# A change to a kernel

A Trainium2 kernel in raw Bass. Each change is traced through the code before it is run; then its result is given, and at the end why.

## The inputs

From the reference program:

~~~python
kernel_name = 'mk_flamingo_gated_d1_seqx_r2_c6c78f'
~~~

The reference program's inputs, by name, type and shape:

~~~text
x: float32 [8, 512, 512]
ctx_1024: float32 [8, 512, 512]
g_xattn: float32 [1]
g_ffn: float32 [1]
L0_xattn_Wq: float32 [512, 512]
L0_xattn_Wk: float32 [512, 512]
L0_xattn_Wv: float32 [512, 512]
L0_xattn_Wo: float32 [512, 512]
L0_xattn_bo: float32 [512]
L0_ffn_gate_w: float32 [512, 8]
L0_ffn_Wu: float32 [8, 512, 128]
L0_ffn_Wv: float32 [8, 512, 128]
L0_ffn_Wo: float32 [8, 128, 512]
~~~

## The kernel

This version passes the check below. Parts that the changes do not touch are left out, as marked.

~~~python
import concourse.bass as bass
from concourse import mybir
from contextlib import ExitStack
F32 = mybir.dt.float32
F16 = mybir.dt.float16
U32 = mybir.dt.uint32
ALU = mybir.AluOpType
ACT = mybir.ActivationFunctionType
AXX = mybir.AxisListType.X
P = 128
XS = 16.0
WS = 256.0
# ... lines 13 to 25 left out
def layernorm_factors(pool, link, stats, work, cst, rs, nb, n):
# ... lines 27 to 29 left out
    pool.tensor_tensor(d, col(1), col(4), ALU.subtract)
    pool.tensor_tensor(s, col(1), col(4), ALU.add)
    link(pool.tensor_tensor(m2, col(2), col(5), ALU.add))
    pool.tensor_tensor(a, d, d, ALU.mult)
    pool.tensor_scalar(m2, m2, 1.0 / n, EPS, ALU.mult, ALU.add)
    link(pool.tensor_scalar(s, s, -0.5, None, ALU.mult))
    link(pool.tensor_tensor(a, a, quarter, ALU.mult))
    link(pool.tensor_tensor(v, a, m2, ALU.add))
    link(pool.tensor_tensor(y, v, neg_half, ALU.pow))
    link(pool.tensor_tensor(rs, y, scale, ALU.mult))
    return pool.tensor_tensor(nb, s, rs, ALU.mult)
def bank_uses(B, TT):
    steps = 4 * B
    names = [(n, t) for t in range(TT) for n in "xc"] + [("v", t) for t in range(TT)]
    names += [(n, g) for g in (-2, -1) for n in "qk"]
    def side(g):
        b, j = divmod(g, 4)
        tiles = (4 * (b + 1) + 2 * (j % 2), 4 * (b + 1) + 2 * (j % 2) + 1)
        if b == B - 1:
            return [], []
        return tuple([("x", t), ("c", t)] if j < 2 else [("v", t)] for t in tiles)
    for g in range(steps):
        b, j = divmod(g, 4)
        if g < steps - 2:
# ... lines 54 to 61 stand in the diff
        names += first
        if j == 1 and b >= 2:
            names.append(("ranks", b - 2))
        if b:
            names.append(("out", g - 4))
        names += second
    for g in range(steps, steps + 6):
        if g < steps + 4:
            names += [("oT", g - 4), ("out", g - 4)]
        names.append(("logits", g - 6))
        if g % 4 == 1:
            names.append(("ranks", g // 4 - 2))
    return names
def layer(nc, x, ctx_in, g1, wq, wk, wv, wo, bo, g2, gate_w, wu, wvf, wof, out, C):
    B, S, D = x.shape
    E, _, R = wu.shape
    HD = 64
    KC = D // P
    TT = S // P
    K = 2
    TK = TT * K
    PAIRS = D // P
    HB = 2 * PAIRS
    TILES = B * TT
    SC2 = XS * XS
    SHIFT = 44.0
    QS = 1.0 / WS
    UR = 2 * P
    ROWS = B * S
# ... lines 91 to 104 stand in the diff
    hi_uses = {name: k for k, name in enumerate(n for n in uses if n[0] in ("x", "c", "v", "q", "k", "oT"))}
    ctx = ExitStack()
    with ctx:
        sb = lambda name, shape, dt=F32: ctx.enter_context(nc.sbuf_tensor(name, shape, dt))
        ps = lambda name, shape, dt=F32: ctx.enter_context(nc.psum_tensor(name, shape, dt))
        sem = lambda name: ctx.enter_context(nc.semaphore(name))
        W = {n: (sb(f"w{n}_hi", [P, KC, D], F16), sb(f"w{n}_lo", [P, KC, D], F16)) for n in "qkvo"}
        tiles = sb("tiles", [P, 12 * KC * S], F16)
# ... lines 113 to 121 left out
        xn = sb("xn", [P, 2, D])
        native = {n: (sb(f"{n}_hi", [P, S], F16), sb(f"{n}_lo", [P, S], F16)) for n in "qk"}
        heads = sb("heads", [P, 4 * 8 * S], F16)
        K1, K2, Q1, Q2 = (heads[:, k * 8 * S:(k + 1) * 8 * S].rearrange("p (s h n) -> p s h n", s=4, h=2)
                          for k in range(4))
        V = sb("V", [P, 2, TT, HB, 2 * HD + 1], F16)
        P32 = sb("P32", [P, TT, S])
        Ph = sb("Ph", [P, 2, TT, S], F16)
        Pl = sb("Pl", [P, 2, TT, S], F16)
        O = [sb(f"O{r}", [P, TT, D]) for r in range(2)]
        oT = (sb("oT_hi", [P, KC, P], F16), sb("oT_lo", [P, KC, P], F16))
        second = sb("second_norm", [P, RING * ROW + 4 * D + 2 * D + 4 * D], F16)
# ... lines 134 to 140 stand in the diff
        x2T = take(4 * D).rearrange("p (k a c n) -> p k a c n", k=2, a=2, c=KC)
        f_slot = [second[:, 0:8 * D], second[:, 8 * D:16 * D],
                  O[1][:].rearrange("p t d -> p (t d)").bitcast(F16)]
        f_raw = [z[:, 0:4 * D].bitcast(F32) for z in f_slot]
        f_split = [z[:, 4 * D:8 * D].rearrange("p (a n) -> p a n", a=2) for z in f_slot]
        tgbo = sb("tgbo", [P, D])
        gate = sb("gate1", [P, 3])
        gate2 = sb("gate2", [P, 3])
# ... lines 149 to 157 left out
        mrow = sb("mrow", [2 * TT, P], F16)
        rec = sb("rec", [P, 2, TT])
        g_stage = sb("gate_w_stage", [P, KC, E])
        Wg = (sb("fg_hi", [P, KC, E], F16), sb("fg_lo", [P, KC, E], F16))
        lg = sb("lg", [P, TT, E])
        top = sb("top", [P, TT, 8])
        idx = sb("idx", [P, TT, 8], U32)
        idf = sb("idf", [P, TT, K])
# ... lines 166 to 168 left out
        w12 = sb("w12", [P, TT, K])
        chosen = sb("chosen", [P, TT, K, E])
        both = sb("both", [P, TT, E], F16)
        rk = sb("rank_counts", [P, TT + 1, E])
        rank = sb("rank", [P, TT, E])
        place = sb("place", [P, TT, K, E])
# ... lines 175 to 185 stand in the diff
        wsel = sb("unit_weights", [P, 4, K])
        wu_s = sb("unit_scales", [P, 2, K])
        spare_h = Ph[:].rearrange("p h t s -> p (h t s)").bitcast(F32)
        at = Count()
        take = lambda n: spare_h[:, at.take(n):at.value]
        ue, unit_expert, unit_off = take(UNITS), take(UNITS).bitcast(U32), take(UNITS).bitcast(U32)
# ... lines 192 to 195 left out
        ucmp = p32[:, E * BE:E * BE + UNITS * E].rearrange("p (u e) -> p u e", e=E)
        ucmp2 = p32[:, E * BE + UNITS * E:E * BE + 2 * UNITS * E].rearrange("p (u e) -> p u e", e=E)
        spare = p32[:, E * BE + 2 * UNITS * E:4 * S]
        th, s32 = spare[:, 0:UR], spare[:, UR:2 * UR]
# ... lines 200 to 206 stand in the diff
        ST = ps("ST", [P, 2, S])
        MX = ps("MX", [P, 2, S])
        PV = ps("PV", [P, 2, 4, P])
        G = ps("G", [P, 2, S])
        U, Vp = MX[:, 0, 0:UR], MX[:, 1, 0:UR]
        Y = [[ST[:, k, :] for k in range(K)], [PV[:, k].rearrange("p a c -> p (a c)") for k in range(K)]]
        turned_f = [G[:, a, :].bitcast(F16) for a in range(2)]
# ... lines 214 to 233 left out
        filled = sem("general_bank_filled")
        hi_done = sem("hi_part_written")
        evacuated = sem("general_bank_evacuated")
# ... lines 237 to 253 left out
        xn2_ready = sem("xn2_written")
        row_split = sem("xn2_row_split")
        x2_turned = [sem(f"xn2_turned{k}") for k in range(2)]
        gw_ld = sem("gate_w_loaded")
        gw_hi = sem("gate_w_hi_written")
        gw_ready = sem("gate_w_ready")
        tanh2_done = sem("f_gate_tanh_done")
# ... lines 261 to 269 stand in the diff
        fw_hi = sem("f_weight_hi_written")
        fw_lo = sem("f_weight_lo_written")
        fw_st = [sem(f"f_weights_stored{k}") for k in range(3)]
        fw_back = {n: sem(f"f{n}_split_loaded") for n in "uvo"}
# ... lines 274 to 285 left out
        STEPS = B * 4
# ... lines 287 to 289 left out
        def spans(w):
            slots = [(TT * w + t) % RING for t in range(TT)]
            cut = slots.index(0) if 0 in slots[1:] else 0
# ... lines 293 to 298 left out
        def _(sp):
# ... lines 300 to 302 left out
            def arrange(g):
                s, _ = slot_and_use(g + 2)
                for n, (one, two) in (("q", (Q1, Q2)), ("k", (K1, K2))):
                    sp.wait_ge(evacuated, use[n, g] + 1)
# ... lines 307 to 319 left out
            def load_residual(n):
                k = n % 2
                since(sp, x2_st[k], n // 2 * 16)
                since(sp, xn2_ready, 2 * (n - 1))
                sp.dma_start(X2[:, k, :], xt[n // TT, n % TT]).then_inc(x2_ld[k], 16)
            def store_x2(n):
                k = n % 2
                sp.wait_ge(evacuated, use["out", n] + 1)
                sp.dma_start(out_t[n], X2[:, k, :]).then_inc(x2_st[k], 16)
            def turn(n):
                k = n % 2
                sp.wait_ge(row_split, n + 1)
# ... lines 332 to 338 stand in the diff
                since(sp, fw_st[k], i // 3 * 16)
                if i == 2:
                    sp.wait_ge(w_ready, 3)
                dst = f_raw[k].rearrange("p (c r) -> p c r", r=R if n != "o" else D)
                src = {"u": wu, "v": wvf}[n].rearrange("e d r -> (e d) r")[e * D:(e + 2) * D] if n != "o" \
# ... lines 344 to 356 left out
            sp.dma_start(tgbo[:], bo.rearrange("(a n) -> a n", a=1).to_broadcast([P, D])).then_inc(const_ld, 16)
            sp.dma_start(gate[:, 0:1], g1.rearrange("(a n) -> a n", a=1).to_broadcast([P, 1])).then_inc(const_ld, 16)
            sp.dma_start(gate2[:, 0:1], g2.rearrange("(a n) -> a n", a=1).to_broadcast([P, 1])).then_inc(const_ld, 16)
            sp.dma_start(g_stage[:], gate_w.rearrange("(c p) e -> p c e", p=P)).then_inc(gw_ld, 16)
            sp.wait_ge(w_ready, 1)
# ... lines 362 to 368 stand in the diff
            arrange(-1)
            max_rows(0)
            def step(b, j):
                g = 4 * b + j
# ... lines 373 to 390 left out
                if g >= 5:
                    turn(g - 5)
                if j == 2 and b < B - 2:
                    for t in range(TT):
# ... lines 395 to 406 stand in the diff
                    for n in "uv":
                        sp.wait_ge(fw_st[0], len(PIECES) // 3 * 16)
                        sp.wait_ge(fw_st[1], len(PIECES) // 3 * 16)
                        sp.wait_ge(fw_st[2], len(PIECES) // 3 * 16)
                        load_split(n)
                if g == STEPS - 2:
                    sp.wait_ge(filled, use["k", STEPS - 3] + 1)
                    load_split("o")
            for b in range(B):
                for j in range(4):
                    step(b, j)
            for g in range(STEPS, STEPS + 5):
                if g < STEPS + 4:
                    load_residual(g - 4)
                turn(g - 5)
# ... lines 422 to 428 stand in the diff
                    sp.wait_ge(scattered[r][h], B // 2 * 2 * K * 16)
            def unit_rows(s):
                r = s % XG
                if s >= XG:
# ... lines 433 to 435 left out
                first = sp.value_load(unit_off[0:1, s:s + 1], min_val=0, max_val=E * REGION - UR)
                sp.dma_start(xg_words[:, r], table[bass.ds(first, UR), :].rearrange("(p k) c -> p k c", k=K)) \
# ... lines 438 to 444 left out
        def _(pool):
            links, holds = Count(0), Count(0)
            def link(ins):
                ins.then_inc(pool_chain, 1)
                pool.wait_ge(pool_chain, links.take() + 1)
            def hold():
                since(pool, held, holds.value)
                nc.gpsimd.tensor_tensor(junk[:], C["ones32"][:, 0:1], C["ones32"][:, 0:1], ALU.mult).then_inc(held, 1)
                holds.take()
            def factors(b):
                pool.wait_ge(stats_ready, (b + 1) * TT)
                layernorm_factors(nc.gpsimd, link, stats, work, C["ln"], rs[:], nb[:], D).then_inc(ln_ready, 1)
            def factors2(n):
# ... lines 458 to 460 left out
                link(nc.gpsimd.tensor_scalar(v, mv[:, k, 1:2], EPS, None, ALU.add))
                link(nc.gpsimd.tensor_tensor(y, v, C["ln"][:, 1, 0:1], ALU.pow))
                link(nc.gpsimd.tensor_scalar(r_, y, XS, None, ALU.mult))
                nc.gpsimd.tensor_scalar(b_, mv[:, k, 0:1], r_, -1.0, ALU.mult, ALU.mult).then_inc(ln2_ready, 1)
            def add_bias(n):
                k = n % 2
                pool.wait_ge(x2_ld[k], (n // 2 + 1) * 16)
# ... lines 468 to 475 stand in the diff
                for t in (2 * h, 2 * h + 1):
                    for k in range(K):
                        c = t * K + k
# ... lines 479 to 484 stand in the diff
            nc.gpsimd.memset(V[:, :, :, :, HD:HD + 1], 1.0).then_inc(init_done, 1)
            nc.gpsimd.memset(Pl[:], 0.0).then_inc(zero_ready, 1)
            pool.wait_ge(xn_ready, TT)
            factors(1)
            pool.wait_ge(tanh_done, 1)
            nc.gpsimd.tensor_scalar(tgbo[:], tgbo[:], gate[:, 1:2], None, ALU.mult).then_inc(tgbo_ready, 1)
            pool.wait_ge(tgbo_ready, 1)
            pool.wait_ge(prefix_st, 16)
            def step(b, j):
# ... lines 494 to 498 left out
                for hh in range(2):
                    hd = b * HB + 2 * j + hh
                    for c in (2, 3):
                        pool.wait_ge(ph_ready, hd * 4 + c + 1)
                        nc.gpsimd.tensor_tensor(Pl[:, hh, c, :], P32[:, c, :], Ph[:, hh, c, :],
                                                ALU.subtract).then_inc(pl_pool, 1)
                    if hh == 0:
                        if g >= 5:
# ... lines 507 to 512 stand in the diff
                for j in range(4):
                    step(b, j)
            for g in range(STEPS, STEPS + 7):
# ... lines 516 to 523 left out
                    scatter(g // 4 - 2, 1)
            for r in range(2):
                pool.wait_ge(x2_st[r], TILES // 2 * 16)
            def unit(s):
# ... lines 528 to 534 stand in the diff
                pool.wait_ge(y_taken, K * (s + 1))
                if s:
                    pool.wait_ge(added[(s - 1) % 2], ((s - 1) // 2 + 1) * 2 * 16)
                for k in range(K):
                    nc.gpsimd.indirect_dma_start(out_rows, bass.IndirectOffsetOnAxis(ids[:, s % 2, k:k + 1], 0),
                                                 y_sb[:, s % 2, k, :], None, compute_op=ALU.add) \
# ... lines 541 to 544 left out
        def _(act):
            def bank(name):
                return G[:, use[name] % 2, :]
            def hi_part(name, dst, scale):
                act.wait_ge(filled, use[name] + 1)
                src = bank(name)
# ... lines 551 to 553 left out
            def normalise(n):
                t = n % TT
                act.wait_ge(ln_ready, n // TT + 1)
                nc.scalar.activation(xn[:, t % 2, :], x_in[:, t, :], ACT.Identity,
# ... lines 558 to 577 left out
            def v_hi(n):
                act.wait_ge(filled, use["v", n] + 1)
                nc.scalar.activation(v_view(n // TT % 2, n % TT, False),
                                     bank(("v", n)).rearrange("p (h d) -> p h d", d=HD),
# ... lines 582 to 587 left out
            def normalise2(n):
                k = n % 2
                act.wait_ge(ln2_ready, n + 1)
                since(act, row_split, n)
                factor = dict(scale=ln2[:, k, 2:3], bias=ln2[:, k, 3:4])
# ... lines 593 to 599 stand in the diff
            def piece_hi(i):
                k = i % 3
                act.wait_ge(fw_ld[k], (i // 3 + 1) * 16)
                nc.scalar.activation(f_split[k][:, 0, :], f_raw[k], ACT.Copy, scale=WS).then_inc(fw_hi, 1)
# ... lines 604 to 609 left out
            nc.scalar.activation(gate2[:, 1:2], gate2[:, 0:1], ACT.Tanh).then_inc(tanh2_done, 1)
# ... lines 611 to 617 left out
            def step(b, j):
                g = 4 * b + j
                more = b < B - 1
# ... lines 621 to 654 left out
            for b in range(B):
# ... lines 656 to 667 left out
            def results(s):
# ... lines 669 to 671 left out
                for k in range(K):
                    act.wait_ge(y_filled, s * K + k + 1)
                    nc.scalar.activation(y_sb[:, r, k, :], Y[r][k], ACT.Identity,
                                         scale=wu_s[:, r, k:k + 1]).then_inc(y_taken, 1)
            unit_hi(0)
            for s in range(UNITS):
# ... lines 678 to 683 left out
                nc.scalar.activation(sT[0][:, s % 2 * UR:(s % 2 + 1) * UR], s32, ACT.Copy).then_inc(s_hi, 1)
# ... lines 685 to 688 left out
        def _(dve):
            links = Count(0)
            def link(ins):
                ins.then_inc(chain, 1)
                dve.wait_ge(chain, links.take() + 1)
            def bank(name):
                return G[:, use[name] % 2, :]
            def lo_part(name, dst, hi_view, scale):
                dve.wait_ge(hi_done, hi_uses[name] + 1)
                src = bank(name)
                if dst.shape[-1] != S:
                    src = src.rearrange("p (c n) -> p c n", c=dst.shape[1])
                nc.vector.scalar_tensor_tensor(out=dst, in0=src, scalar=scale, in1=hi_view,
                                               op0=ALU.mult, op1=ALU.subtract).then_inc(evacuated, 1)
# ... lines 703 to 710 left out
            def negate(n):
                dve.wait_ge(mx_taken, n)
                nc.vector.tensor_scalar(mneg[:], mx[:].rearrange("p h t -> p (h t)"), -1.0 / SC2, SHIFT,
                                        ALU.mult, ALU.add).then_inc(mneg_ready, 1)
# ... lines 715 to 722 left out
            def v_lo(n):
                r, t = n // TT % 2, n % TT
                dve.wait_ge(hi_done, hi_uses["v", n] + 1)
                nc.vector.scalar_tensor_tensor(
                    out=V[:, r, t, :, HD + 1:], in0=bank(("v", n)).rearrange("p (h d) -> p h d", d=HD), scalar=QS,
                    in1=V[:, r, t, :, 0:HD], op0=ALU.mult, op1=ALU.subtract).then_inc(evacuated, 1)
            def head_out(hd, r):
# ... lines 730 to 734 left out
                nc.vector.tensor_tensor(O[r][:, :, h * HD:(h + 1) * HD], PV[:, hh, :, 0:HD],
                                        rec[:, hh, :].unsqueeze(2).to_broadcast([P, TT, HD]),
                                        ALU.mult).then_inc(o_ready, 1)
            def probs_lo(hd, hh, c):
                dve.wait_ge(ph_ready, hd * 4 + c + 1)
                nc.vector.tensor_tensor(Pl[:, hh, c, :], P32[:, c, :], Ph[:, hh, c, :],
                                        ALU.subtract).then_inc(pl_vec, 1)
            def x2_rows(n):
                k = n % 2
                dve.wait_ge(filled, use["out", n] + 1)
                dve.wait_ge(xb_ready, n + 1)
                nc.vector.scalar_tensor_tensor(out=X2[:, k, :], in0=bank(("out", n)), scalar=gate[:, 2:3],
                                               in1=X2[:, k, :], op0=ALU.mult, op1=ALU.add).then_inc(evacuated, 1)
                dve.wait_ge(evacuated, use["out", n] + 1)
                link(nc.vector.bn_stats(row_stats[:], X2[:, k, :]))
                since(dve, ln2_ready, n - 1)
                nc.vector.bn_aggr(mv[:, k, :], row_stats[:]).then_inc(x2_stat, 1)
            def weight_lo(n, k):
                dve.wait_ge(w_hi, k + 1)
                nc.vector.scalar_tensor_tensor(out=W[n][1][:].rearrange("p c n -> p (c n)"),
                                               in0=stage[n][:].rearrange("p c n -> p (c n)"), scalar=WS,
                                               in1=W[n][0][:].rearrange("p c n -> p (c n)"),
                                               op0=ALU.mult, op1=ALU.subtract).then_inc(w_ready, 1)
            def piece_lo(i):
                k = i % 3
                dve.wait_ge(fw_hi, i + 1)
                nc.vector.scalar_tensor_tensor(out=f_split[k][:, 1, :], in0=f_raw[k], scalar=WS,
                                               in1=f_split[k][:, 0, :], op0=ALU.mult, op1=ALU.subtract).then_inc(fw_lo, 1)
            def take_logits(n):
                dve.wait_ge(filled, use["logits", n] + 1)
                nc.vector.tensor_scalar(lg[:, n % TT, :], bank(("logits", n))[:, 0:E], 1.0 / (XS * WS), None,
                                        ALU.mult).then_inc(evacuated, 1)
            def best_two(w):
                dve.wait_ge(evacuated, use["logits", TT * w + 3] + 1)
# ... lines 769 to 772 left out
                nc.vector.tensor_tensor(gap[:], top[:, :, 1:2].rearrange("p t o -> p (t o)"),
                                        top[:, :, 0:1].rearrange("p t o -> p (t o)"), ALU.subtract).then_inc(gap_ready, 1)
# ... lines 775 to 777 left out
                link(nc.vector.tensor_copy(idf[:], idx[:, :, 0:K]))
                link(nc.vector.tensor_tensor(chosen[:].rearrange("p t k e -> p (t k) e"),
                                             C["iota"][:].unsqueeze(1).to_broadcast([P, TK, E]),
                                             idf[:].rearrange("p t k -> p (t k)").unsqueeze(2).to_broadcast([P, TK, E]),
                                             ALU.is_equal))
                nc.vector.tensor_tensor(both[:], chosen[:, :, 0, :], chosen[:, :, 1, :], ALU.add).then_inc(both_ready, 1)
            def take_ranks(w):
                dve.wait_ge(filled, use["ranks", w] + 1)
                nc.vector.tensor_copy(rk[:].rearrange("p t e -> p (t e)"), bank(("ranks", w))[:, 0:(TT + 1) * E]) \
                    .then_inc(evacuated, 1)
            def places(w):
                dve.wait_ge(exp_ready, w + 1)
                link(nc.vector.tensor_scalar(den[:], gexp[:], 1.0, None, ALU.add))
                first, other = (w12[:, :, k:k + 1].rearrange("p t o -> p (t o)") for k in range(K))
                link(nc.vector.reciprocal(first, den[:]))
                dve.wait_ge(evacuated, use["ranks", w] + 1)
                nc.vector.tensor_tensor(other, gexp[:], first, ALU.mult)
                link(nc.vector.tensor_tensor(rank[:], rk[:, 0:TT, :], base[:].unsqueeze(1).to_broadcast([P, TT, E]),
                                             ALU.add))
                nc.vector.tensor_tensor(base[:], base[:], rk[:, TT, :], ALU.add)
                for k in range(K):
                    last = nc.vector.tensor_tensor(place[:, :, k, :], chosen[:, :, k, :], rank[:], ALU.mult)
# ... lines 800 to 824 stand in the diff
                before, block_, limit, off, over = (uw[:, k, :] for k in range(5))
                link(nc.vector.tensor_tensor(nt[:, 0, :], base[:], C["start"][:], ALU.subtract))
                nc.vector.tensor_scalar(nt[:, 1, :], nt[:, 0, :], float(-UR), None, ALU.add)
                link(nc.vector.tensor_tensor(cmp, nt[:, 0, :].unsqueeze(2).to_broadcast([P, E, BE]),
                                             C["thr"][:].unsqueeze(1).to_broadcast([P, E, BE]), ALU.is_gt))
                link(nc.vector.tensor_reduce(cum[:, 0, :], cmp, AXX, ALU.add))
                for k, d in enumerate((1, 2, 4)):
                    nc.vector.tensor_copy(cum[:, k + 1, 0:d], cum[:, k, 0:d])
                    link(nc.vector.tensor_tensor(cum[:, k + 1, d:E], cum[:, k, d:E], cum[:, k, 0:E - d], ALU.add))
                link(nc.vector.tensor_tensor(ucmp, spread_e(cum[:, 3, :]), spread_u(C["unit_no"][:]), ALU.is_le))
                nc.vector.tensor_reduce(limit, ucmp, AXX, ALU.add)
                link(nc.vector.tensor_tensor(ucmp2, ucmp, spread_e(cum[:, 0, :]), ALU.mult))
                link(nc.vector.tensor_reduce(before, ucmp2, AXX, ALU.add))
                nc.vector.tensor_scalar(ue, limit, float(E - 1), None, ALU.min)
                link(nc.vector.tensor_tensor(block_, C["unit_no"][:], before, ALU.subtract))
                link(nc.vector.tensor_tensor(over, limit, ue, ALU.subtract))
                nc.vector.tensor_copy(unit_expert, ue).then_inc(table_ready, 1)
                link(nc.vector.scalar_tensor_tensor(out=block_, in0=over, scalar=float(BE), in1=block_,
                                                    op0=ALU.mult, op1=ALU.add))
                link(nc.vector.tensor_tensor(ucmp, spread_e(C["iota"][:]), spread_u(ue), ALU.is_equal))
                nc.vector.tensor_scalar(block_, block_, float(UR), None, ALU.mult)
                link(nc.vector.tensor_tensor(ucmp2, ucmp, spread_e(nt[:, 1, :]), ALU.mult))
                link(nc.vector.tensor_reduce(limit, ucmp2, AXX, ALU.add))
                link(nc.vector.tensor_tensor(limit, limit, block_, ALU.min))
                link(nc.vector.scalar_tensor_tensor(out=off, in0=ue, scalar=float(REGION), in1=limit,
                                                    op0=ALU.mult, op1=ALU.add))
                nc.vector.tensor_scalar(unit_off, off, float(UR), None, ALU.add).then_inc(table_ready, 1)
                link(nc.vector.tensor_tensor(over, block_, limit, ALU.subtract))
                link(nc.vector.tensor_tensor(valid, C["row_no"][:].unsqueeze(1).to_broadcast([P, UNITS, K]),
                                             over.unsqueeze(2).to_broadcast([P, UNITS, K]), ALU.is_ge))
# ... lines 855 to 860 left out
            for h, row in ((0, HD), (1, 0)):
                nc.vector.memset(K2[row:row + 1, :, h, :], SC2).then_inc(init_done, 1)
            dve.wait_ge(tanh_done, 1)
            nc.vector.tensor_scalar(gate[:, 2:3], gate[:, 1:2], 1.0 / (XS * WS), None, ALU.mult).then_inc(gate_ready, 1)
# ... lines 865 to 871 stand in the diff
                                           op1=ALU.subtract).then_inc(gw_ready, 1)
            for n in range(TT):
                v_lo(n)
            for g in (-2, -1):
# ... lines 876 to 884 left out
            def step(b, j):
                g = 4 * b + j
                more = b < B - 1
# ... lines 888 to 909 left out
                    lo_part(("k", g), native["k"][1][:], native["k"][0][:], QS)
                if b == 0:
                    piece_lo(3 * j)
                if g:
# ... lines 914 to 921 stand in the diff
                    best_two(b - 2)
                if b:
                    lo_part(("oT", g - 4), oT[1][:], oT[0][:], 1.0)
                probs_lo(hd + 1, 1, 0)
# ... lines 926 to 929 left out
                if j == 3 and b < B - 2:
# ... lines 931 to 946 left out
            for b in range(B):
                for j in range(4):
                    step(b, j)
            head_out(B * HB - 1, (B - 1) % 2)
# ... lines 951 to 958 left out
                    places(g // 4 - 2)
            unit_table()
            def unit_lo(s):
                dve.wait_ge(m_filled, 2 * s + 2)
# ... lines 963 to 969 stand in the diff
                link(nc.vector.scalar_tensor_tensor(out=wsel[:, 1, :], in0=column(3), scalar=ue[:, s:s + 1], in1=column(2),
                                                    op0=ALU.not_equal, op1=ALU.mult))
                link(nc.vector.tensor_tensor(wsel[:, 2, :], wsel[:, 0, :], wsel[:, 1, :], ALU.add))
                since(dve, y_taken, (s - 1) * K)
                nc.vector.tensor_tensor(wu_s[:, s % 2, :], wsel[:, 2, :], valid[:, s, :], ALU.mult).then_inc(w_sel, 1)
            unit_lo(0)
            unit_weights(0)
            for s in range(UNITS):
                dve.wait_ge(tanh_ready, s + 1)
                nc.vector.scalar_tensor_tensor(out=th, in0=th, scalar=1.0, in1=U,
                                               op0=ALU.add, op1=ALU.mult).then_inc(a_done, 1)
# ... lines 981 to 984 left out
                nc.vector.scalar_tensor_tensor(out=s32, in0=th, scalar=XS * 0.5 / (XS * WS) ** 2,
                                               in1=Vp, op0=ALU.mult, op1=ALU.mult).then_inc(s_done, 1)
                dve.wait_ge(s_hi, s + 1)
                half = slice(s % 2 * UR, (s % 2 + 1) * UR)
                nc.vector.tensor_tensor(sT[1][:, half], s32, sT[0][:, half], ALU.subtract).then_inc(s_lo, 1)
# ... lines 990 to 992 left out
        def _(pe):
            def bank(name):
                u = use[name]
                since(pe, evacuated, u - 1)
                return G[:, u % 2, :]
            def product(out_, parts, n0=0, n1=None):
                n1 = len(parts) if n1 is None else n1
                for n in range(n0, n1):
                    a, m = parts[n]
                    last = nc.tensor.matmul(out_, a, m, start=(n == 0), stop=(n == len(parts) - 1))
                return last
            def split_parts(stat, mov):
                return [(stat(a, c), mov(m, c)) for c in range(KC) for a, m in PASSES]
            def transposes(name, src):
                g = bank(name)
                for c in range(KC):
                    last = nc.tensor.transpose(g[:, c * P:(c + 1) * P], src[:, c * P:(c + 1) * P], C["ident"][:])
                last.then_inc(filled, 1)
# ... lines 1011 to 1015 left out
            def v_tile(n):
                r, t = n // TT % 2, n % TT
                parts = split_parts(lambda a, c: cT[r][a][:, c, t * P:(t + 1) * P], lambda m, c: W["v"][m][:, c, :])
                product(bank(("v", n)), parts).then_inc(filled, 1)
# ... lines 1020 to 1035 left out
            def max_transpose(g):
                pe.wait_ge(mneg_ready, g + 1)
                nc.tensor.transpose(MX[0:2 * TT, g % 2, 0:P], mneg[:], C["ident"][:]).then_inc(mx_filled, 1)
# ... lines 1039 to 1065 left out
            def out_project(n):
                g = bank(("out", n))
                pe.wait_ge(evacuated, use["oT", n] + 1)
                product(g, split_parts(lambda a, c: oT[a][:, c, :],
                                       lambda m, c: W["o"][m][:, c, :])).then_inc(filled, 1)
            def logits(n):
                g = bank(("logits", n))
                k = n % 2
                pe.wait_ge(x2_turned[k], (n // 2 + 1) * 32)
                parts = [(x2T[:, k, a, c, :], Wg[m][:, c, :]) for c in range(KC) for a, m in PASSES + ((1, 1),)]
                product(g[:, 0:E], parts).then_inc(filled, 1)
            def ranks(w):
                g = bank(("ranks", w))
                pe.wait_ge(both_ready, w + 1)
                for t in range(TT + 1):
                    for k in range(min(t + 1, TT)):
# ... lines 1082 to 1091 stand in the diff
            pe.wait_ge(evacuated, 2 * TT)
            for n in range(TT):
                v_tile(n)
            for g in (-2, -1):
                for n in "qk":
                    product(bank((n, g)), qk_parts(n, g)).then_inc(filled, 1)
# ... lines 1098 to 1103 left out
            def step(b, j):
                g = 4 * b + j
                more = b < B - 1
# ... lines 1107 to 1120 left out
                for k in range(4):
# ... lines 1122 to 1124 left out
                    if proj and k % 2 == 0:
                        dst = bank((n, g))
                        if j == 2 and k == 0:
                            pe.wait_ge(evacuated, use[n, g])
                        product(dst, parts[n], 0, 6)
                    maxima(2 * k + 1)
                    if k % 2 == 0:
                        last_head(k // 2)
                    if proj and k % 2 == 1:
                        product(dst, parts[n], 6).then_inc(filled, 1)
                scores(b, j, 4)
# ... lines 1136 to 1143 stand in the diff
                if g < STEPS - 1:
                    max_transpose(g + 1)
                scores(b, j, 5)
                if more:
# ... lines 1148 to 1160 left out
            for b in range(B):
                for j in range(4):
                    step(b, j)
            for t in range(TT):
                weighted(B * HB - 1, t)
            pe.wait_ge(o_ready, B * HB)
            for g in range(STEPS, STEPS + 6):
                if g < STEPS + 4:
                    transposes(("oT", g - 4), O[(B - 1) % 2][:, g - STEPS, :])
# ... lines 1170 to 1173 left out
            def unit_transposes(s):
                r = s % XG
                pe.wait_ge(rows_ld[r], (s // XG + 1) * 16)
                for a, taken in ((0, t_hi), (1, t_lo)):
                    since(pe, taken, s)
# ... lines 1179 to 1185 stand in the diff
                for k, (m, a, c) in enumerate(parts):
                    w = FW[n][m][:, bass.ds(e, 1), c * P:(c + 1) * P].rearrange("p o n -> p (o n)")
                    last = nc.tensor.matmul(dst, w, uT[:, s % 2, a, c * UR:(c + 1) * UR], start=k == 0,
                                            stop=k == len(parts) - 1)
                last.then_inc(done, 1)
            def down(s, e):
                pe.wait_ge(s_lo, s + 1)
                r = s % 2
                for t in range(K):
                    since(pe, y_taken, (s - 2) * K + t + 1)
                    for a, m in PASSES:
                        w = FW["o"][m][:, bass.ds(e, 1), :].rearrange("p o n -> p (o n)")
# ... lines 1198 to 1203 left out
            pe.wait_ge(evacuated, len(uses))
# ... lines 1205 to 1223 left out
def program(nc, x, ctx_1024, g_xattn, g_ffn, wq, wk, wv, wo, bo, gate_w, wu, wvf, wof, out):
    B, S, D = x.shape
    E = wu.shape[0]
    TT, UR, ROWS = S // P, 2 * P, B * S
    UNITS = ROWS * 2 // UR + E - 1
    with ExitStack() as ctx:
        sb = lambda name, shape, dt=F32: ctx.enter_context(nc.sbuf_tensor(name, shape, dt))
        written = ctx.enter_context(nc.semaphore("constants_written"))
        C = {"ident": sb("identity", [P, P]), "ident16": sb("identity16", [P, P], F16),
             "tri": sb("tri", [P, P], F16), "ones": sb("ones", [P, P], F16),
# ... lines 1234 to 1240 stand in the diff
            def _(dve):
                for k, value in enumerate(LN_CONSTANTS):
                    nc.vector.memset(C["ln"][:, k, :], value)
                nc.vector.memset(C["ones"][:], 1.0)
                dve.wait_ge(written, 3)
                nc.vector.tensor_copy(C["ident16"][:], C["ident"][:])
                nc.vector.tensor_copy(C["tri"][:], above[:])
            @block.gpsimd
            def _(pool):
                iota = lambda z, step, first, per_row: nc.gpsimd.iota(
# ... lines 1251 to 1254 left out
                nc.gpsimd.affine_select(out=C["ident"][:], in_=wide[:], compare_op=ALU.is_equal, fill=0.0, base=0,
                                        pattern=[[-1, P]], channel_multiplier=1).then_inc(written, 1)
                nc.gpsimd.affine_select(out=above[:], in_=wide[:], compare_op=ALU.is_gt, fill=0.0, base=0,
                                        pattern=[[1, P]], channel_multiplier=-1).then_inc(written, 1)
                iota(C["iota"], 1, 0, 0)
                iota(C["start"], ROWS + UR, UR, 0)
                iota(C["thr"], UR, 0, 0)
# ... lines 1262 to 1267 stand in the diff
_INS = ["x", "ctx_1024", "g_xattn", "g_ffn", "L0_xattn_Wq", "L0_xattn_Wk", "L0_xattn_Wv", "L0_xattn_Wo",
        "L0_xattn_bo", "L0_ffn_gate_w", "L0_ffn_Wu", "L0_ffn_Wv", "L0_ffn_Wo"]
def kernel(**inputs):
    import numpy as _np
# ... lines 1272 to 1276 left out
    for name in _INS:
        a = _np.ascontiguousarray(inputs[name])
        arrays[f"in_{name}_dram"] = a
        args.append(nc.dram_tensor(f"in_{name}_dram", a.shape, _mybir.dt.from_np(a.dtype), kind="ExternalInput").ap())
    out = nc.dram_tensor("out_0_dram", (8, 512, 512), _mybir.dt.float32, kind="ExternalOutput").ap()
# ... lines 1282 to 1284 left out
~~~

## The check

Each version is built for the chip and then run in the instruction-level simulator with its race detector on. The run must end, and the outputs must be finite and agree with the reference within bounds. A version can fail by a data race, a semaphore race, a deadlock, NaN or inf, wrong values, a read of memory that it has not written, or a refusal by the build. The simulator fills memory that was never written with NaN and refuses most reads of bytes that still belong to an earlier tile.

## Change 1, to the kernel above

~~~diff
--- before.py
+++ after.py
@@ -54,8 +54,6 @@
             names += [("q", g), ("k", g)]
         if g >= 6:
             names.append(("logits", g - 6))
-        if g == 10:
-            names.append(("safe", 0))
         if b:
             names.append(("oT", g - 4))
         first, second = side(g)
@@ -91,14 +89,15 @@
     REGION = UR + ROWS
     BE = ROWS // UR
     UNITS = ROWS * K // UR + E - 1
-    ROW = 2 * D + 8
+    HEAD = 8
+    ROW = HEAD + 2 * D
     RING, XG = 6, 3
     PASSES = ((0, 0), (0, 1), (1, 0))
     xt = x.rearrange("b (t p) d -> b t p d", p=P)
     ct = ctx_in.rearrange("b (t p) d -> b t p d", p=P)
     out_t = out.rearrange("b (t p) d -> (b t) p d", p=P)
     out_rows = out.rearrange("b s d -> (b s) d")
-    table = nc.dram_tensor("expert_rows", (E * REGION, ROW // 2), U32, kind="Internal").ap()
+    table = nc.dram_tensor("expert_rows", (E * REGION + P, ROW // 2), U32, kind="Internal").ap()
     fw_dram = {n: nc.dram_tensor(f"f{n}_split", (P, 2, E, D), F16, kind="Internal").ap() for n in "uvo"}
     uses = bank_uses(B, TT)
     use = {name: k for k, name in enumerate(uses)}
@@ -134,7 +133,8 @@
         at = Count()
         take = lambda n: second[:, at.take(n):at.value]
         rows = take(RING * ROW).rearrange("p (s c) -> p s c", c=ROW)
-        tail = rows[:, :, 2 * D:ROW].bitcast(F32)
+        head = rows[:, :, 0:HEAD].bitcast(F32)
+        row_part = lambda n, a: rows[:, n % RING, HEAD + a * D:HEAD + (a + 1) * D]
         row_words = rows.bitcast(U32)
         X2 = take(4 * D).bitcast(F32).rearrange("p (k d) -> p k d", k=2)
         xn2 = take(2 * D).bitcast(F32)
@@ -175,11 +175,10 @@
         pos_f = sb("pos_f", [P, TK])
         pos_st = sb("pos_staged", [P, 2, TK], U32)
         base = sb("base", [P, E])
-        first_out = sb("first_outsider", [P, TT, E])
-        outsider = sb("outsider_number", [P, TT, E], F16)
-        safe = sb("safe_rows", [P, E, K, 4])
+        out_rank = sb("outsider_rank", [P, 2, TT, E])
+        out_pos = sb("outsider_places", [P, TT, E], U32)
+        out_head = sb("outsider_heads", [P, TT, 4])
         junk = sb("junk", [P, 1])
-        junk2 = sb("junk2", [P, 1])
         nt = sb("nt", [P, 2, E])
         cum = sb("cum", [P, 4, E])
         ids = sb("row_numbers", [P, 2, K], U32)
@@ -200,7 +199,7 @@
         sT = [spare[:, (2 + a) * UR:(3 + a) * UR].bitcast(F16) for a in range(2)]
         xg = heads[:, 0:XG * K * ROW].rearrange("p (r k c) -> p r k c", r=XG, k=K)
         xg_words = xg.rearrange("p r k c -> p (r k) c").bitcast(U32).rearrange("p (r k) c -> p r k c", k=K)
-        xg_tail = xg[:, :, :, 2 * D:ROW].rearrange("p r k c -> p (r k) c").bitcast(F32)
+        xg_head = xg[:, :, :, 0:HEAD].rearrange("p r k c -> p (r k) c").bitcast(F32)
         uT = heads[:, XG * K * ROW:XG * K * ROW + 8 * D].rearrange("p (r a n) -> p r a n", r=2, a=2)
         y_sb = heads[:, XG * K * ROW + 8 * D:XG * K * ROW + 16 * D].bitcast(F32) \
             .rearrange("p (r k d) -> p r k d", r=2, k=K)
@@ -261,9 +260,8 @@
         gap_ready = sem("logit_gap_ready")
         exp_ready = sem("gap_exp_ready")
         both_ready = sem("choices_ready")
-        outsider_ready = sem("outsiders_ready")
-        safe_ready = sem("safe_rows_ready")
-        safe_st = sem("safe_rows_stored")
+        outsider_ready = sem("outsider_places_ready")
+        outsider_st = sem("outsider_numbers_stored")
         pos_ready = sem("places_ready")
         scattered = [[sem(f"rows_scattered{r}{h}") for h in range(2)] for r in range(2)]
         fw_ld = [sem(f"f_weights_loaded{k}") for k in range(3)]
@@ -332,7 +330,7 @@
                 if n >= 2:
                     sp.wait_ge(filled, use["logits", n - 2] + 1)
                 for a in range(2):
-                    sp.dma_start_transpose(x2T[:, k, a], rows[:, n % RING, a * D:(a + 1) * D]).then_inc(x2_turned[k], 16)
+                    sp.dma_start_transpose(x2T[:, k, a], row_part(n, a)).then_inc(x2_turned[k], 16)
             def load_piece(i):
                 n, e = PIECES[i]
                 k = i % 3
@@ -362,7 +360,7 @@
             sp.dma_start(stage["o"][:], wo.rearrange("(c p) n -> p c n", p=P)).then_inc(w_ld["o"], 16)
             sp.wait_ge(zero_ready, 1)
             zeros = Pl[:].rearrange("p h t s -> p (h t s)")[:, 0:K * ROW].bitcast(U32).unsqueeze(1).to_broadcast([P, E, K * ROW // 2])
-            sp.dma_start(table.rearrange("(e r) c -> e r c", e=E)[:, 0:UR].rearrange("e (p k) c -> p e (k c)", k=K),
+            sp.dma_start(table[0:E * REGION].rearrange("(e r) c -> e r c", e=E)[:, 0:UR].rearrange("e (p k) c -> p e (k c)", k=K),
                          zeros).then_inc(prefix_st, 16)
             sp.wait_ge(init_done, 2)
             arrange(-2)
@@ -395,12 +393,6 @@
                         load_tile(b + 2, t)
                 if b:
                     store_x2(g - 4)
-                if 11 <= g < 15:
-                    sp.wait_ge(safe_ready, 1)
-                    for e in (2 * (g - 11), 2 * (g - 11) + 1):
-                        row0 = e * REGION
-                        sp.dma_start(table[row0:row0 + UR, D:D + 4].rearrange("(p k) c -> p k c", k=K),
-                                     safe[:, e].bitcast(U32)).then_inc(safe_st, 16)
                 if g == STEPS - 6:
                     sp.wait_ge(filled, use["k", g - 1] + 1)
                     sp.wait_ge(filled, use["c", TILES - 1] + 1)
@@ -422,7 +414,7 @@
                 if g < STEPS + 4:
                     store_x2(g - 4)
             sp.wait_ge(table_ready, 2)
-            sp.wait_ge(safe_st, E * 16)
+            sp.wait_ge(outsider_st, E * TT * 16)
             sp.wait_ge(prefix_st, 16)
             for r in range(2):
                 for h in range(2):
@@ -468,8 +460,7 @@
                 nc.gpsimd.tensor_tensor(X2[:, k, :], X2[:, k, :], tgbo[:], ALU.add).then_inc(xb_ready, 1)
             def row_lo(n):
                 pool.wait_ge(xn2_ready, 2 * n + 2)
-                nc.gpsimd.tensor_tensor(rows[:, n % RING, D:2 * D], xn2, rows[:, n % RING, 0:D],
-                                        ALU.subtract).then_inc(row_split, 1)
+                nc.gpsimd.tensor_tensor(row_part(n, 1), xn2, row_part(n, 0), ALU.subtract).then_inc(row_split, 1)
             def scatter(w, h):
                 pool.wait_ge(pos_ready, w + 1)
                 hold()
@@ -479,6 +470,13 @@
                         nc.gpsimd.indirect_dma_start(table, bass.IndirectOffsetOnAxis(pos_st[:, w % 2, c:c + 1], 0),
                                                      row_words[:, (TT * w + t) % RING, :], None) \
                             .then_inc(scattered[w % 2][h], 16)
+            def name_outsiders(t):
+                if t == 0:
+                    pool.wait_ge(outsider_ready, 1)
+                    hold()
+                for e in range(E):
+                    nc.gpsimd.indirect_dma_start(table.rearrange("r (q w) -> (r q) w", w=4), bass.IndirectOffsetOnAxis(out_pos[:, t, e:e + 1], 0),
+                                                 out_head[:, t, :].bitcast(U32), None).then_inc(outsider_st, 16)
             nc.gpsimd.memset(K2, 0.0).then_inc(init_done, 1)
             nc.gpsimd.memset(Q2, 0.0).then_inc(init_done, 1)
             factors(0)
@@ -507,6 +505,8 @@
                             row_lo(g - 5)
                         if g >= 10 and j >= 2:
                             scatter(b - 2, j - 2)
+                        if g in (12, 13, 16, 17):
+                            name_outsiders((12, 13, 16, 17).index(g))
                 if j == 3 and b < B - 2:
                     factors(b + 2)
             for b in range(B):
@@ -528,7 +528,7 @@
                 r = s % XG
                 pool.wait_ge(rows_ld[r], (s // XG + 1) * 16)
                 since(pool, added[s % 2], s // 2 * 2 * 16)
-                ins = nc.gpsimd.tensor_copy(ids[:, s % 2, :], xg_tail[:, r * K:(r + 1) * K, 0:1].rearrange("p k o -> p (k o)"))
+                ins = nc.gpsimd.tensor_copy(ids[:, s % 2, :], xg_head[:, r * K:(r + 1) * K, 0:1].rearrange("p k o -> p (k o)"))
                 ins.then_inc(ids_ready, 1)
                 pool.wait_ge(ids_ready, s + 1)
                 hold()
@@ -593,7 +593,7 @@
                 nc.scalar.activation(xn2, X2[:, k, :], ACT.Identity, **factor).then_inc(xn2_ready, 1)
                 if n >= RING:
                     act.wait_ge(*scatters_of(n - RING))
-                nc.scalar.activation(rows[:, n % RING, 0:D], X2[:, k, :], ACT.Identity, **factor).then_inc(xn2_ready, 1)
+                nc.scalar.activation(row_part(n, 0), X2[:, k, :], ACT.Identity, **factor).then_inc(xn2_ready, 1)
             def gap_exp(w):
                 act.wait_ge(gap_ready, w + 1)
                 nc.scalar.activation(gexp[:], gap[:], ACT.Exp).then_inc(exp_ready, 1)
@@ -800,25 +800,26 @@
                 link(last)
                 link(nc.vector.tensor_reduce(pos_f[:], place[:].rearrange("p t k e -> p (t k) e"), AXX, ALU.add))
                 for s0, t0, n in spans(w):
-                    nc.vector.tensor_scalar(tail[:, s0:s0 + n, 1:1 + K], w12[:, t0:t0 + n, :], gate2[:, 2:3], None, ALU.mult)
-                    nc.vector.tensor_copy(tail[:, s0:s0 + n, 0:1].rearrange("p t o -> p (t o)"),
+                    nc.vector.tensor_scalar(head[:, s0:s0 + n, 1:1 + K], w12[:, t0:t0 + n, :], gate2[:, 2:3], None, ALU.mult)
+                    nc.vector.tensor_copy(head[:, s0:s0 + n, 0:1].rearrange("p t o -> p (t o)"),
                                           C["tokid"][:, TT * w + t0:TT * w + t0 + n])
-                    nc.vector.tensor_copy(tail[:, s0:s0 + n, 3:4], idf[:, t0:t0 + n, 0:1])
+                    nc.vector.tensor_copy(head[:, s0:s0 + n, 3:4], idf[:, t0:t0 + n, 0:1])
                 if w >= 2:
                     for h in range(2):
                         dve.wait_ge(scattered[w % 2][h], w // 2 * 2 * K * 16)
                 nc.vector.tensor_copy(pos_st[:, w % 2], pos_f[:]).then_inc(pos_ready, 1)
             def outsiders():
                 number = C["tokid"][:, 0:TT].unsqueeze(2).to_broadcast([P, TT, E])
-                link(nc.vector.tensor_tensor(first_out[:], rk[:, 0:TT, :], number, ALU.is_equal))
-                link(nc.vector.tensor_tensor(first_out[:], first_out[:], both[:], ALU.is_gt))
-                nc.vector.tensor_tensor(outsider[:], first_out[:], number, ALU.mult).then_inc(outsider_ready, 1)
-            def take_safe():
-                dve.wait_ge(filled, use["safe", 0] + 1)
-                nc.vector.tensor_copy(safe[:, :, :, 0], bank(("safe", 0))[:, 0:E].unsqueeze(2).to_broadcast([P, E, K])) \
-                    .then_inc(evacuated, 1)
-                dve.wait_ge(evacuated, use["safe", 0] + 1)
-                nc.vector.tensor_copy(junk2[:], safe[:, 0, 0, 0:1]).then_inc(safe_ready, 1)
+                spare_row, list_row = C["spare_row"][:, 0:1], C["start"][:].unsqueeze(1).to_broadcast([P, TT, E])
+                before, good = out_rank[:, 0], out_rank[:, 1]
+                nc.vector.tensor_copy(out_head[:, :, 0:1].rearrange("p t o -> p (t o)"), C["tokid"][:, 0:TT])
+                link(nc.vector.tensor_tensor(before, number, rk[:, 0:TT, :], ALU.subtract))
+                link(nc.vector.tensor_scalar(good, before, float(UR), None, ALU.is_lt))
+                link(nc.vector.tensor_tensor(good, good, both[:], ALU.is_gt))
+                link(nc.vector.tensor_tensor(before, before, list_row, ALU.add))
+                link(nc.vector.tensor_scalar(before, before, spare_row, float(-UR), ALU.subtract, ALU.add))
+                link(nc.vector.tensor_tensor(before, before, good, ALU.mult))
+                nc.vector.tensor_scalar(out_pos[:], before, spare_row, float(ROW // 8), ALU.add, ALU.mult).then_inc(outsider_ready, 1)
             def unit_table():
                 spread_e = lambda z: z.unsqueeze(1).to_broadcast([P, UNITS, E])
                 spread_u = lambda z: z.unsqueeze(2).to_broadcast([P, UNITS, E])
@@ -865,7 +866,7 @@
             dve.wait_ge(tanh2_done, 1)
             nc.vector.tensor_scalar(gate2[:, 2:3], gate2[:, 1:2], 1.0 / (XS * WS), None, ALU.mult).then_inc(gate_ready, 1)
             nc.vector.tensor_copy(base[:], C["start"][:]).then_inc(gate_ready, 1)
-            nc.vector.memset(safe[:], 0.0)
+            nc.vector.memset(out_head[:], 0.0)
             dve.wait_ge(gate_ready, 3)
             dve.wait_ge(gw_hi, 1)
             nc.vector.scalar_tensor_tensor(out=Wg[1][:], in0=g_stage[:], scalar=WS, in1=Wg[0][:], op0=ALU.mult,
@@ -914,8 +915,6 @@
                     head_out(hd - 1, (hd - 1) // HB % 2)
                 if g >= 6:
                     take_logits(g - 6)
-                if g == 10:
-                    take_safe()
                 if nmax:
                     max_rows(mxn + 8, odd)
                 if j == 1 and b >= 2:
@@ -963,7 +962,7 @@
                 nc.vector.tensor_copy(uT[:, s % 2, 1, :], turned_f[1]).then_inc(t_lo, 1)
             def unit_weights(s):
                 r = s % XG
-                column = lambda i: xg_tail[:, r * K:(r + 1) * K, i:i + 1].rearrange("p k o -> p (k o)")
+                column = lambda i: xg_head[:, r * K:(r + 1) * K, i:i + 1].rearrange("p k o -> p (k o)")
                 dve.wait_ge(rows_ld[r], (s // XG + 1) * 16)
                 nc.vector.scalar_tensor_tensor(out=wsel[:, 0, :], in0=column(3), scalar=ue[:, s:s + 1], in1=column(1),
                                                op0=ALU.is_equal, op1=ALU.mult)
@@ -1082,10 +1081,6 @@
                         last = nc.tensor.matmul(g[:, t * E:(t + 1) * E], C["tri"][:] if k == t else C["ones"][:],
                                                 both[:, k, :], start=k == 0, stop=k == min(t, TT - 1))
                 last.then_inc(filled, 1)
-            def safe_rows():
-                g = bank(("safe", 0))
-                pe.wait_ge(outsider_ready, 1)
-                product(g[:, 0:E], [(C["ones"][:], outsider[:, t, :]) for t in range(TT)]).then_inc(filled, 1)
             for n in range(TT):
                 token_tile(n)
             pe.wait_ge(w_ready, 3)
@@ -1136,8 +1131,6 @@
                 last_head(2, 3)
                 if g >= 6:
                     logits(g - 6)
-                if g == 10:
-                    safe_rows()
                 if b:
                     pe.wait_ge(o_ready, b * HB)
                     transposes(("oT", g - 4), O[(b - 1) % 2][:, j, :])
@@ -1179,7 +1172,7 @@
                     for c in range(KC):
                         for k in range(K):
                             last = nc.tensor.transpose(turned_f[a][:, c * UR + k * P:c * UR + (k + 1) * P],
-                                                       xg[:, r, k, a * D + c * P:a * D + (c + 1) * P], C["ident16"][:])
+                                                       xg[:, r, k, HEAD + a * D + c * P:HEAD + a * D + (c + 1) * P], C["ident16"][:])
                     last.then_inc(m_filled, 1)
             def up(n, dst, e, s, done):
                 parts = [(m, a, c) for c in range(KC) for m, a in PASSES]
@@ -1234,7 +1227,8 @@
              "ones32": sb("ones32", [P, 1]), "ln": sb("ln_constants", [P, len(LN_CONSTANTS), TT]),
              "iota": sb("expert_numbers", [P, E]), "start": sb("list_starts", [P, E]),
              "thr": sb("block_starts", [P, ROWS // UR]), "unit_no": sb("unit_numbers", [P, UNITS]),
-             "tokid": sb("token_numbers", [P, B * TT]), "row_no": sb("window_row_numbers", [P, 2])}
+             "tokid": sb("token_numbers", [P, B * TT]), "row_no": sb("window_row_numbers", [P, 2]),
+             "spare_row": sb("spare_table_row", [P, 1])}
         with nc.sbuf_tensor("wide_ones", [P, P], F32) as wide, nc.sbuf_tensor("above", [P, P], F32) as above, \
                 nc.Block() as block:
             @block.vector
@@ -1262,6 +1256,7 @@
                 iota(C["unit_no"], 1, 0, 0)
                 iota(C["tokid"], P, 0, 1)
                 iota(C["row_no"], 1, 0, 2)
+                iota(C["spare_row"], 1, E * (ROWS + UR), 1)
                 nc.gpsimd.memset(C["ones32"][:], 1.0)
                 pool.wait_ge(written, 3)
         layer(nc, x, ctx_1024, g_xattn, wq, wk, wv, wo, bo, g_ffn, gate_w, wu, wvf, wof, out, C)
~~~

### Trace

1. Hunks in order.
 - `bank_uses` loses `("safe", 0)` at g == 10.
 - `ROW = HEAD + 2 * D`, and `table` gains P rows.
 - `tail` becomes `head`, and `row_part` is new.
 - `first_out`, `outsider`, `safe` and `junk2` are replaced by `out_rank`, `out_pos` and `out_head`.
 - `xg_tail` becomes `xg_head`.
 - Semaphores `safe_ready` and `safe_st` go, and `outsider_st` comes.
 - `turn` and `row_lo` use `row_part`, and the prefix fill is cut to `table[0:E * REGION]`.
 - The SP stores of `safe` go, and SP waits `outsider_st` for E*TT*16.
 - Pool gains `name_outsiders` at g 12, 13, 16 and 17, and reads ids from `xg_head`.
 - ACT writes `row_part(n, 0)`, and `places` writes `head`.
 - `outsiders` is rewritten, and `take_safe` and `safe_rows` go.
 - A memset covers `out_head`, and transposes add HEAD.
 - `C["spare_row"]` is new.

2. Sizes. D = 512, E = 8, TT = 4, K = 2, UR = 256, ROWS = 4096 and REGION = 4352. ROW is 1032 both before and after, so `second`, `heads` and the XG slices keep their sizes. The table has 34816 + 128 = 34944 rows of 516 words. SBUF per partition: 256 + 128 + 64 bytes and 4 for `spare_row` come in, against 128 + 64 + 256 + 4 leaving. The balance is zero.

3. Row layout. Each slot now has 8 fp16 of head (16 bytes, four fp32), then hi at 8..519 and lo at 520..1031. Writers and readers:
 - ACT writes `row_part(n, 0)`.
 - Pool writes `row_part(n, 1)` from it.
 - SP transposes both.
 - DVE writes `head` columns 0, 1:3 and 3:4.
 - The scatter moves the full 516 words.
 - On the way back `HEAD + a * D + c * P` ends at 8 + 512 + 512 = 1032, the row's end.
 
 `xg_head` columns 0 (id), 1 and 2 (weights) and 3 (first expert) match what `places` stores. No use of `tail` is left in the printed lines.

4. Does the DMA transpose lose its alignment? The Trainium skill's DMA transpose page asks for 32-byte alignment on the SBUF side. The row stride is 2064 bytes, which is 16 mod 32. The passing kernel's source starts at slot*2064 + a*1024, so odd slots stood at 16 mod 32. The new source starts at slot*2064 + 16 + a*1024, which puts even slots at 16 and odd slots at 0. These are the same two residues, both already exercised. The destination `x2T` does not move, and fp16 alignment holds.

5. Bank bookkeeping. `("safe", 0)` sat after logits(4) at g = 10. PE's `safe_rows()`, DVE's `take_safe()` and the list entry all go, so `filled` and `evacuated` each lose one increment. Every printed wait computes its target from `use[...]` or `len(uses)`, and `G[:, use % 2]` shifts parity on PE, ACT and DVE together. `hi_uses` never held "safe". The order at g = 10 becomes logits then oT, as at g = 9 or 11. Nothing hangs here.

6. Arithmetic of `outsiders`. `number` = 128t + p. `rk[:, 0:TT]` holds earlier choosers of e, so `before` = number − rk is the count of earlier outsiders, 0 or more. `good` = before < 256, then `good > both` leaves 1 only for a non-chooser. `start` = e*4352 + 256. After the add and the `subtract`/`add` pair, `before` is e*4352 + rank − (34816 + p). Multiplied by `good` and with spare_row added back, it is e*4352 + rank, or 34816 + p.
 - Token 0, outsider of e = 0: row 0.
 - Rank 255, e = 7: 30464 + 255 = 30719.
 - Not good, p = 127: 34943.
 
 Times `ROW // 8` = 129 the maximum is 4,507,647, below 2^24, so fp32 is exact. The view `"r (q w) -> (r q) w", w=4` has 516/4 = 129 groups per row and 34944*129 rows, so the index is in range and lands on the head.

7. Coverage of prefix rows. If e has fewer than 256 outsiders among 512 tokens, some prefix rows keep zeros. Then more than 256 tokens chose e, and its window offset is at least the list start, since `limit` is capped by count − 256. The prefix is not read. Otherwise all 256 rows get distinct ids with zero weights, as the zero fill gives; the other `out_head` columns are zero by the memset.

8. DVE ordering. Each read of `before` or `good` follows a `link` on its writer. `out_head` column 0 is written unlinked, but the following `link` instructions and `outsider_ready` on the last instruction stand behind it on the FIFO engine. The memset is far earlier, with many waits between. `both` and `rk` are consumed before DVE itself overwrites them. The line calling `outsiders()` is left out, but the old PE wait on `outsider_ready` at g = 10 was met before the old `take_safe`, which puts the call before that point of DVE's order.

9. Pool. At g = 12 it waits `outsider_ready` >= 1, calls `hold()` and issues 8 indirect DMAs for t = 0; g = 13, 16 and 17 issue t = 1, 2 and 3. That is 32 DMAs times 16 = 512, equal to `E * TT * 16`. SP waits for the complete total before unit rows are read, so no partial count is used. `out_pos` and `out_head` are not rewritten.

10. DRAM order. The prefix fill wrote rows e*4352 .. +255, and Pool waits `prefix_st` 16 before its steps. List scatters write from e*4352 + 256 on, disjoint from outsider rows. Unit reads follow `outsider_st` and `scattered`.

11. Do the spare rows collide? Inside one DMA each partition's spare row is distinct. Across the 8 experts and 4 tiles, partition p can write row 34816 + p many times, with no wait between DMAs. Within one t the bytes are identical; across t they differ. No unit reads them: `max_val=E * REGION - UR` ends the last window at 34815. So results cannot change. Whether the race detector resolves run-time indices of an indirect destination is not shown. It does not treat each scatter as a write of the whole table, since the passing `scatter` issues several unordered ones. This stays an open risk of a reported race.

12. Constants. `iota(C["spare_row"], 1, E * (ROWS + UR), 1)` gives 34816 + p with names in scope, inside the block that ends before `layer`. As a [P, 1] fp32 scalar operand it is legal, and the other DVE operands are SBUF with matching shapes.

13. Weighing. Layout, banks, counts and arithmetic all close. The riskiest access is the repeated store to spare rows; the limit in `value_load` keeps it from any reader, and only an address-resolving detector would object. The forecast is a pass, with a data race as the main alternative.

Verdict before the run: it passes the check (chance of passing: 66 in 100).

### Result

The version failed with a data race.

~~~text
RaceCondition: Single-core race (core 0)
WRITE(expert_rows) without proper synchronization with prior op WRITE(expert_rows) that updates outsider_numbers_stored to 16, but this WRITE only waited on outsider_numbers_stored >= 0. Both are SDMA packets (numbered per (queue, engine) ring, over the whole run, in the order their producers registered them): prior is packet #8 on SWDGE queue 0 (qPoolDynamic) engine 0; current is packet #9 on SWDGE queue 0 (qPoolDynamic) engine 0: same ring (engine 0), but no packet from #8 up to (not including) #9 carries DMB or WB, and a bit on the later packet itself orders nothing before it. Remedy: DMB o [cut]
Prior Instruction I-2050 :  PL DMACopy out=[dt.uint32@expert_rows_set:[[4, 4507776], [1, 4]]] in=[dt.uint32@outsider_heads_set:[[16, 128], [1, 4]], dt.uint32@outsider_places_set:[[32, 128], [1, 1]], R[Pool_last_index_2048]] queue=qPoolDynamic mode=Copy oob_is_err=True cce_op=AluOpType.bypass single_packet=False ant_dge_precooked=False  update:S[outsider_numbers_stored]+=16
Current Instruction I-2053 :  PL DMACopy out=[dt.uint32@expert_rows_set:[[4, 4507776], [1, 4]]] in=[dt.uint32@outsider_heads_set:[[16, 128], [1, 4]], dt.uint32@outsider_places_set+1:[[32, 128], [1, 1]], R[Pool_last_index_2051]] queue=qPoolDynamic mode=Copy oob_is_err=True cce_op=AluOpType.bypass single_packet=False ant_dge_precooked=False  update:S[outsider_numbers_stored]+=16
~~~

## Trying a fix

Step 11 found it: I-2050 and I-2053 are `name_outsiders(0)` for e = 0 and 1 (`outsider_places`, then +1), packets #8 and #9 of engine 0. A token that chose both experts writes one spare row twice. Each (t, e, p) needs its own spare row.

~~~diff
--- before.py
+++ after.py
@@ -98,5 +98,5 @@
     out_t = out.rearrange("b (t p) d -> (b t) p d", p=P)
     out_rows = out.rearrange("b s d -> (b s) d")
-    table = nc.dram_tensor("expert_rows", (E * REGION + P, ROW // 2), U32, kind="Internal").ap()
+    table = nc.dram_tensor("expert_rows", (E * REGION + TT * E * P, ROW // 2), U32, kind="Internal").ap()
     fw_dram = {n: nc.dram_tensor(f"f{n}_split", (P, 2, E, D), F16, kind="Internal").ap() for n in "uvo"}
     uses = bank_uses(B, TT)
@@ -811,5 +811,6 @@
             def outsiders():
                 number = C["tokid"][:, 0:TT].unsqueeze(2).to_broadcast([P, TT, E])
-                spare_row, list_row = C["spare_row"][:, 0:1], C["start"][:].unsqueeze(1).to_broadcast([P, TT, E])
+                spare_no = C["tokid"][:, 0:TT * E].rearrange("p (t e) -> p t e", e=E)
+                list_row = C["start"][:].unsqueeze(1).to_broadcast([P, TT, E])
                 before, good = out_rank[:, 0], out_rank[:, 1]
                 nc.vector.tensor_copy(out_head[:, :, 0:1].rearrange("p t o -> p (t o)"), C["tokid"][:, 0:TT])
@@ -818,7 +819,10 @@
                 link(nc.vector.tensor_tensor(good, good, both[:], ALU.is_gt))
                 link(nc.vector.tensor_tensor(before, before, list_row, ALU.add))
-                link(nc.vector.tensor_scalar(before, before, spare_row, float(-UR), ALU.subtract, ALU.add))
+                link(nc.vector.scalar_tensor_tensor(out=before, in0=before, scalar=float(-UR - E * REGION), in1=spare_no,
+                                                    op0=ALU.add, op1=ALU.subtract))
                 link(nc.vector.tensor_tensor(before, before, good, ALU.mult))
-                nc.vector.tensor_scalar(out_pos[:], before, spare_row, float(ROW // 8), ALU.add, ALU.mult).then_inc(outsider_ready, 1)
+                link(nc.vector.scalar_tensor_tensor(out=before, in0=before, scalar=float(E * REGION), in1=spare_no,
+                                                    op0=ALU.add, op1=ALU.add))
+                nc.vector.tensor_scalar(out_pos[:], before, float(ROW // 8), None, ALU.mult).then_inc(outsider_ready, 1)
             def unit_table():
                 spread_e = lambda z: z.unsqueeze(1).to_broadcast([P, UNITS, E])
@@ -1228,6 +1232,5 @@
              "iota": sb("expert_numbers", [P, E]), "start": sb("list_starts", [P, E]),
              "thr": sb("block_starts", [P, ROWS // UR]), "unit_no": sb("unit_numbers", [P, UNITS]),
-             "tokid": sb("token_numbers", [P, B * TT]), "row_no": sb("window_row_numbers", [P, 2]),
-             "spare_row": sb("spare_table_row", [P, 1])}
+             "tokid": sb("token_numbers", [P, B * TT]), "row_no": sb("window_row_numbers", [P, 2])}
         with nc.sbuf_tensor("wide_ones", [P, P], F32) as wide, nc.sbuf_tensor("above", [P, P], F32) as above, \
                 nc.Block() as block:
@@ -1257,5 +1260,4 @@
                 iota(C["tokid"], P, 0, 1)
                 iota(C["row_no"], 1, 0, 2)
-                iota(C["spare_row"], 1, E * (ROWS + UR), 1)
                 nc.gpsimd.memset(C["ones32"][:], 1.0)
                 pool.wait_ge(written, 3)
~~~

`tokid` has B * TT = 32 columns, exactly TT * E, holding 128c + p. The spare rows become 34816 to 38911, one per write, and the good rows are distinct already, so no two outsider stores meet. The largest index is 38911 * 129 = 5,019,519, below 2^24. SBUF shrinks slightly; the table grows in DRAM only. The passing `scatter` suggests that the detector resolves indices; otherwise the same message returns. An untested ordering behind this race remains possible. Chance of passing: 84 in 100.

The patched version passed the check.

The run confirms that spare rows 34816 + 128 * (8t + e) + p remove the overlap with no added wait between the DMAs (the one added `link` is a wait on DVE, before `outsider_ready`), so the patch cures the fault; it was not run on a chip. By the same rule a completion wait between two stores that can meet would also order them, so a spare row for each (t, e, p) is one cure and not the only one. The patch keeps the change whole. It gives up 3968 more table rows in DRAM, and the slice of `tokid` has enough columns only because E does not exceed B (both are 8). The run did not test dropping `C["spare_row"]` alone. The printed code shows no second place to mend.

## Why change 1 failed

The deciding rule, from the message and the Trainium skill's DMA page, is that sharing a ring does not order two writes; a completion wait does. Before the change, SP stored `safe` once per expert at its own `e * REGION`, so no two stores met.

In the failing version no unit reads the spare rows, and within one `t` the bytes are equal. By the code, a chip's results would not change; only the checker objects.

The trace in hindsight. Step 11 found the exact collision: "partition p can write row 34816 + p many times, with no wait between DMAs". It then answered with "No unit reads them" and left the race as an open risk. That answers wrong values, not the check, which forbids two unordered writes to the same DRAM even when nothing reads the result.

The step also treated address resolution as open, though its own evidence pointed the other way. The passing `scatter` issues several indirect DMAs into `table` without waits, so the detector does not take each as a write of the whole table. Real addresses were then the natural basis. The pass of the patched version, which adds no wait between the DMAs, agrees with that.

Step 13 repeated the error by resting the pass on the `value_load` limit, and step 9 counted only the total of 512 without asking whether the 32 DMAs were disjoint. Step 5 says that every printed wait takes its target from `use[...]` or `len(uses)`, which is not so: `pe.wait_ge(evacuated, 2 * TT)` is printed too. It is harmless, because it comes long before the removed use. The sizes in step 2, the alignment in step 4 and the index range in step 6 recount correctly.

To carry over. When unwanted lanes of several unordered indirect DMAs are sent to a dump area, check that the dump address differs between the DMAs as well as between partitions. That nobody reads the area protects the values but not against a data race report.
